# A change to a kernel

A Trainium2 kernel in raw Bass. Each change is traced through the code before it is run; then its result is given, and at the end why.

## The inputs

From the reference program:

~~~python
kernel_name = 'mk_prb_d2_jaxref_r8_6b1a92'
~~~

The reference program's inputs, by name, type and shape:

~~~text
L0_attn_hidden_states: float32 [2, 1024, 256]
L0_attn_W_qkvz: float32 [256, 12288]
L0_attn_W_ba: float32 [256, 64]
L0_attn_conv_w: float32 [8192, 4]
L0_attn_dt_bias: float32 [32]
L0_attn_A_log: float32 [32]
L0_attn_norm_w: float32 [128]
L0_attn_W_out: float32 [4096, 256]
L0_ffn_W_r: float32 [8, 256]
L0_ffn_b_r: float32 [8]
L0_ffn_W1: float32 [1024, 256]
L0_ffn_b1: float32 [1024]
L0_ffn_W2: float32 [256, 1024]
L0_ffn_b2: float32 [256]
L0_ffn_A1: float32 [8, 8, 256]
L0_ffn_B1: float32 [8, 1024, 8]
L0_ffn_A2: float32 [8, 8, 1024]
L0_ffn_B2: float32 [8, 256, 8]
L1_attn_Wq: float32 [16, 256]
L1_attn_Wk: float32 [16, 256]
L1_attn_Wog: float32 [256, 256]
L1_attn_Wig: float32 [256, 256]
L1_attn_Wo: float32 [256, 256]
L1_attn_g_norm_w: float32 [256]
L1_ffn_w_gate: float32 [256, 1024]
L1_ffn_w_up: float32 [256, 1024]
L1_ffn_w_down: float32 [1024, 256]
~~~

## The kernel

This version passes the check below. Parts that the changes do not touch are left out, as marked.

~~~python
from contextlib import ExitStack, contextmanager
import concourse.bass as bass
from concourse import mybir
F32 = mybir.dt.float32
U32 = mybir.dt.uint32
ALU = mybir.AluOpType
ACT = mybir.ActivationFunctionType
AX = mybir.AxisListType
P = 128
B, T, D = 2, 1024, 256
KT = D // P
C = T // P
NT = B * C
HK, HV, DK = 16, 32, 128
U = 4
# ... lines 16 to 22 left out
class Step:
# ... lines 24 to 29 left out
    def at(self, scale=1, add=0):
        return self.count(scale * self.off + add, scale * SLOTS)
    def done(self, back=0):
        return self.at(1, 1 - back)
    def pairs(self, scale=1, add=0):
        return self.count(scale * (self.off // 2) + add, scale * SLOTS // 2)
    def head(self, scale=1, add=0):
        return self.count(scale * (self.off // C) + add, scale * SLOTS // C)
# ... lines 38 to 40 left out
    def back(self, lag):
        return Step(self.i, self.k - lag)
# ... lines 43 to 45 left out
def phase_semaphores(nc):
    held = []
    def new(name):
        held.append(nc.alloc_semaphore(name))
        return held[-1]
    yield new
    nc.clear_and_free_semaphores(held)
    nc.all_engine_barrier()
def masks(nc, ctx):
# ... lines 55 to 61 left out
    made = ctx.enter_context(nc.semaphore("masks_made"))
# ... lines 63 to 78 left out
def delta_rule(nc, ins, m, acc, xn, xnT, gates):
    S_P, S_S, S_F, S_L, S_D, S_E = 0, 1, 2, 5, 6, 7
    RING = 4
    with ExitStack() as ctx:
# ... lines 83 to 102 left out
        N = [sb(f"N{r}", [P, U, P]) for r in range(RING)]
        attn = [sb(f"attn{r}", [P, U, P]) for r in range(RING)]
        kd = [sb(f"kd{r}", [P, U, P]) for r in range(RING)]
        vb = [sb(f"vb{r}", [P, U, P]) for r in range(RING)]
        Tp = [sb(f"Tp{r}", [P, 2, U, 64]) for r in range(2)]
        Wp = [sb(f"Wp{r}", [P, 2, U, 64]) for r in range(2)]
        Wf = sb("Wf", [P, U, P])
# ... lines 110 to 117 left out
        Xs64 = sb("Xs64", [P, U, 64])
        S = sb("S", [P, U, P])
# ... lines 120 to 128 left out
        bank = [ctx.enter_context(nc.psum_tensor(f"bank{i}", [P, 512], F32)) for i in range(8)]
        bU = [b[:].rearrange("p (u n) -> p u n", u=U) for b in bank]
        bB = [b[:].rearrange("p (b n) -> p b n", b=B) for b in bank]
        bH = [b[:, 0:256].rearrange("p (u n) -> p u n", u=U) for b in bank]
        bG = [b[:, 256:512].rearrange("p (u n) -> p u n", u=U) for b in bank]
# ... lines 134 to 148 left out
        (x16_mm, w1_mm, w2_mm, w3_mm, x64_mm, w64_mm) = (ev(n) for n in (
            "x16_mm", "w1_mm", "w2_mm", "w3_mm", "x64_mm", "w64_mm"))
        (xs_rdy, w1_rdy, w2_rdy, w3_rdy, t64_rdy, xs64_rdy, w64_rdy) = (ev(n) for n in (
            "xs_rdy", "w1_rdy", "w2_rdy", "w3_rdy", "t64_rdy", "xs64_rdy", "w64_rdy"))
# ... lines 153 to 177 left out
        def ends(eng, s, sem, t, back=0):
            if s.i is None:
                wait(eng, sem, min(t.done(back), STEPS))
        def held(eng, val):
            if not isinstance(val, int):
                eng.to_reg(val)
            return val
        def wait(eng, sem, val):
            if not (isinstance(val, int) and val <= 0):
                eng.wait_ge(sem, val)
# ... lines 188 to 193 left out
        with nc.Block() as block:
            @block.sync
            def _(sp):
# ... lines 197 to 205 left out
                def weights(s):
# ... lines 207 to 209 left out
                    if t.c == 0:
                        free = held(sp, t.at(1, -1))
# ... lines 212 to 218 left out
                    if t.c == 1:
                        free = held(sp, t.at(1, -1))
# ... lines 221 to 225 left out
                    if t.c == 5:
                        free = held(sp, t.at(1, -5))
# ... lines 228 to 230 left out
                    if t.c == 7:
                        free = held(sp, t.at(1, -7))
# ... lines 233 to 235 left out
                def base_out(s):
# ... lines 237 to 239 left out
                    rows, made, before, sent, solved = (held(sp, v) for v in (
                        t.pairs(ROWS, ROWS), t.pairs(1, 1), t.pairs(32), t.pairs(16, 16), t.at(1, -2)))
# ... lines 242 to 244 left out
                    wait(sp, t_in, before)
# ... lines 246 to 249 left out
                    wait(sp, w_in, before)
# ... lines 251 to 262 left out
                def dump(s):
# ... lines 264 to 266 left out
                    made, read, sent, free = (held(sp, v) for v in (t.done(), t.pairs(16), t.at(16, 16), t.pairs()))
# ... lines 268 to 270 left out
                    sp.dma_start(units(nd, U * (t.c % 2), U), N[t.c % RING][:]).then_inc(n_out, 16)
# ... lines 272 to 284 left out
            def _(pool):
                pool.memset(conv[0][:], 0.0).then_inc(setup, 1)
                pool.memset(S[:], 0.0)
                pool.memset(Wf[:], 0.0)
# ... lines 289 to 313 left out
                def derive(s):
# ... lines 315 to 318 left out
                    made, free = held(pool, t.done()), held(pool, t.done(6))
# ... lines 320 to 367 left out
                def base_start(t):
                    read, sent = held(pool, t.pairs(16, 16)), held(pool, t.pairs(16))
# ... lines 370 to 376 left out
                    pool.wait_ge(base_in, t.pairs(2, 1))
                    pool.memset(Tb[:].rearrange("p i c -> p (i c)")[:, ::17], 1.0).then_inc(base_in, 1)
                    pool.wait_ge(base_in, t.pairs(2, 2))
                def base_row(t, j):
                    tmp = btmp[:, 0:(15 - j) * j].rearrange("p (i c) -> p i c", c=j)
                    if j > 1:
                        pool.wait_ge(row_rdy, t.pairs(ROWS, j - 1))
# ... lines 384 to 386 left out
                    pool.wait_ge(tmp_rdy, t.pairs(ROWS, j))
# ... lines 388 to 395 left out
                def base_rest(s):
# ... lines 397 to 400 left out
                        base_row(t, j)
                    pool.wait_ge(m["made"], 2)
                    pool.wait_ge(row_rdy, t.pairs(ROWS, ROWS))
                    pool.tensor_copy(Wb[:], Tb[:].rearrange("p i c -> p c i")).then_inc(base_rdy, 1)
                def norm_scale(s):
                    c = last_chunk(s, S_E + 1)
                    if c is None or c >= C:
                        return
                    two = slice(2 * c, 2 * c + 2)
                    pool.wait_ge(ln_mv, c + 1)
                    pool.tensor_scalar(lrs[:, two], lmv[:, two, 1], LN_EPS, None, ALU.add).then_inc(ln_ve, 1)
                    pool.wait_ge(ln_ve, c + 1)
                    pool.tensor_tensor(lrs[:, two], lrs[:, two], mhalf[:, 0:2], ALU.pow).then_inc(ln_rs, 1)
                def body(s):
                    derive(s)
                    causal(s)
                    halo(s)
                    base_rest(s)
                    step_gates(s)
                    out_scale(s)
                    base_first(s)
                    norm_scale(s)
                pipeline(pool, body)
            @block.tensor
            def _(pe):
                pe.wait_ge(setup, 4)
                def state_in(s):
                    t = s.back(S_D)
                    if not t.live:
                        return
                    wait(pe, S_rdy, t.done(1))
                    wait(pe, gT_rdy, t.done(2))
                    ends(pe, s, o_rdy, t, 1)
                    for j, done in enumerate((ks_mm, qs_mm)):
                        for b in range(B):
                            i = pe.matmul(bB[6 + j][:, b], chunk(kq_of(t), t, j, b),
                                          S[:, 2 * b:2 * b + 2, :].rearrange("p v n -> p (v n)"), start=True, stop=True)
                        i.then_inc(done, 1)
                def x16(s):
                    t = s.back(S_L)
# ... lines 441 to 450 stand in the diff
                    i.then_inc(x16_mm, 1)
                def w1(s):
                    t = s.back(S_L)
                    if not t.live:
                        return
                    W = Wp[t.c // 2 % 2][:, t.c % 2]
                    loaded, before, done = held(pe, t.pairs(32, 32)), held(pe, t.done(1)), held(pe, t.done())
# ... lines 458 to 464 stand in the diff
                    i.then_inc(w1_mm, 1)
                def w2(s):
                    t = s.back(S_L)
                    if not t.live:
                        return
                    done = held(pe, t.done())
                    pe.wait_ge(m["made"], 2)
                    wait(pe, w1_rdy, done)
                    for u in range(U):
                        for h in (slice(0, 64), slice(64, P)):
                            i = pe.matmul(bH[5][h, u], Xs[h, u, :], Wk[0][h, u, :], start=True, stop=True)
                    i.then_inc(w2_mm, 1)
                def w3(s):
                    t = s.back(S_L)
                    if not t.live:
                        return
                    done = held(pe, t.done())
                    pe.wait_ge(m["made"], 2)
                    wait(pe, w2_rdy, done)
                    for u in range(U):
                        pe.matmul(bG[4][0:64, u], Wk[1][0:64, u, :], Xs[0:64, u, :], start=True, stop=True)
                    for u in range(U):
                        for h in (slice(0, 64), slice(64, P)):
# ... lines 488 to 502 stand in the diff
                    if not t.live:
# ... lines 504 to 513 stand in the diff
                    if not t.live:
                        return
                    y = kq_of(t)
                    wait(pe, y_rdy, t.pairs(2, 1))
                    wait(pe, kd_rdy, t.done(1))
                    for j in range(2):
                        for b in range(B):
                            i = pe.transpose(bU[2][:, 2 * j + b], chunk(y, t, j, b), m["ident"][:])
                    i.then_inc(kq_tp, 1)
                    wait(pe, N_rdy, t.done(1))
                    wait(pe, attn_rdy, t.done(1))
                    for b in range(B):
                        i = pe.matmul(bB[3][:, b], chunk(y, t, 0, b), y[:, :, b, (t.c % 2) * P:(t.c % 2 + 1) * P],
                                      start=True, stop=True)
                    i.then_inc(gram_mm, 1)
                    pe.wait_ge(gtri_rdy, t.done())
                    wait(pe, zz_rdy, t.done(4))
                    ends(pe, s, araw_rdy, t, -1)
                    pe.matmul(bank[1][:], m["gt"][:], gtri[:].rearrange("p u n -> p (u n)"), start=True,
                              stop=True).then_inc(dt_mm, 1)
                def values(s):
                    t = s.back(S_F)
                    if not t.live:
                        return
                    wait(pe, y_rdy, t.pairs(2, 2))
                    wait(pe, acc_rdy, t.done(6))
                    ends(pe, s, braw_rdy, t, -1)
                    for b in range(B):
                        for v in range(2):
                            i = pe.transpose(bU[0][:, 2 * b + v], chunk(yv, t, v, b), m["ident"][:])
                    i.then_inc(v_tp, 1)
                def project(s, j):
                    t = s.back(S_P)
                    if not t.live:
                        return
                    w = wv if t.c % 2 else wkq
                    if t.c % 2:
                        pe.wait_ge(wv_in, t.head(32, 32))
                    else:
                        pe.wait_ge(wkq_in, t.head(64, 64))
                    if j:
                        wait(pe, vb_rdy, t.done(2))
                        ends(pe, s, braw_rdy, t, 1)
                    else:
                        wait(pe, exp_rdy, t.done(2))
                        ends(pe, s, araw_rdy, t, 1)
                    q = t.c // 2
                    for k in range(KT):
                        i = pe.matmul(bank[1 - j][:], w[:, k, j * P:(j + 1) * P],
                                      xnT[:, k, q * 512:(q + 1) * 512].rearrange("p (c b n) -> p b c n", c=2, b=B),
                                      start=(k == 0), stop=(k == KT - 1))
                    i.then_inc(pb_mm if j else pa_mm, 1)
                def zproj(s):
                    t = s.back(S_L)
# ... lines 568 to 570 left out
                    wait(pe, araw_rdy, min(t.done(-S_L), STEPS) if t.i is None else t.done(-S_L))
                    ends(pe, s, exp_rdy, t, S_F - S_L)
# ... lines 573 to 579 left out
                def solve(s):
# ... lines 581 to 584 left out
                    pe.wait_ge(w64_rdy, t.done())
                    for u in range(U):
                        i = pe.matmul(bU[6][:, u], Wf[:, u, :], R[:, u, :], start=True, stop=True)
                    i.then_inc(u_mm, 1)
                def apply(s):
# ... lines 590 to 593 left out
                    pe.wait_ge(oq_rdy, t.done())
                    for u in range(U):
                        i = pe.matmul(bU[7][:, u], kd[t.c % RING][:, u, :], Us[:, u, :], start=True, stop=True)
                    i.then_inc(up_mm, 1)
                    for u in range(U):
                        i = pe.matmul(bU[6][:, u], attn[t.c % RING][:, u, :], Us[:, u, :], start=True, stop=True)
                    i.then_inc(au_mm, 1)
                def gated_tp(s):
                    t = s.back(S_E)
                    if not t.live:
                        return
                    pe.wait_ge(gatn_rdy, t.done())
                    wait(pe, o_rdy, min(t.done(-1), STEPS) if t.i is None else t.done(-1))
                    for u in range(U):
                        i = pe.transpose(bU[6][:, u], gatn[:, u, :], m["ident"][:])
                    i.then_inc(g_tp, 1)
                def project_out(s):
                    t = s.back(S_E)
                    if not t.live:
                        return
                    pe.wait_ge(gT_rdy, t.done())
                    wait(pe, wo_in, t.head(16, 16))
                    wait(pe, braw_rdy, min(t.done(-S_E), STEPS) if t.i is None else t.done(-S_E))
                    ends(pe, s, vb_rdy, t, S_F - S_E)
                    ends(pe, s, acc_rdy, t, 1)
                    for h in range(2):
                        for v in range(2):
                            i = pe.matmul(bB[0][:, h], gT[:, 2 * h + v, :], wout[:, v, :], start=(v == 0), stop=(v == 1))
                    i.then_inc(out_mm, 1)
                def norm_tp(s):
                    c = last_chunk(s, S_E + 3)
                    if c is None or c >= C:
                        return
                    pe.wait_ge(ln_xn, c + 1)
                    pe.wait_ge(kd_rdy, STEPS)
                    if c:
                        pe.wait_ge(ln_out, c)
                    for k in range(KT):
                        for h in range(2):
                            i = pe.transpose(bU[2][:, 2 * k + h], xn[:, 2 * c + h, k * P:(k + 1) * P], m["ident"][:])
# ... lines 634 to 651 stand in the diff
                    norm_tp(s)
                pipeline(pe, body)
            @block.scalar
            def _(act):
                act.wait_ge(setup, 4)
                act.wait_ge(nw_in, 16)
                def silu(s):
                    t = s.back(S_S)
                    if not t.live:
                        return
                    wait(act, tap_a[0], t.done())
                    wait(act, tap_b[0], t.done())
                    if t.c % 2:
                        wait(act, v_tp, t.at(1, -1))
                    else:
                        wait(act, qs_mm, t.at(1, -6))
                    y = yv if t.c % 2 else kq_of(t)
                    act.activation(y[:], conv[t.c % 2][:], ACT.Tanh, scale=0.5).then_inc(tanh_rdy, 1)
                def ztanh(s):
                    t = s.back(S_D)
                    if not t.live:
                        return
                    act.wait_ge(z_mm, t.done())
                    wait(act, gat_rdy, t.done(1))
                    act.activation(zz[:], bB[1], ACT.Tanh, scale=0.5).then_inc(zt_rdy, 1)
                def from_state(s):
                    t = s.back(S_D)
                    if not t.live:
                        return
                    act.wait_ge(qs_mm, t.done())
                    wait(act, o_rdy, t.done(1))
                    for u in range(U):
                        i = act.activation(oq[:, u, :], bU[7][:, u], ACT.Copy, scale=gs[t.c][:, GAM, u:u + 1])
                    i.then_inc(oq_rdy, 1)
                def norms(s):
                    t = s.back(S_F)
                    if not t.live:
                        return
                    act.wait_ge(kq_tp, t.done())
                    for q in range(4):
# ... lines 692 to 698 left out
                    wait(act, N_rdy, t.done(1))
                    wait(act, attn_rdy, t.done(1))
                    act.activation(ET[:], bU[1], ACT.Exp).then_inc(exp_rdy, 1)
                def kdec(s):
                    t = s.back(S_F)
                    if not t.live:
                        return
                    act.wait_ge(gs_rdy, t.done())
                    wait(act, up_mm, t.done(RING))
                    for u in range(U):
                        i = act.activation(kd[t.c % RING][:, u, :], bU[2][:, u // 2], ACT.Copy, scale=gs[t.c][:, DEC, u:u + 1])
                    i.then_inc(kd_rdy, 1)
                def vscale(s):
                    t = s.back(S_F)
                    if not t.live:
                        return
                    act.wait_ge(v_tp, t.done())
                    act.wait_ge(der_rdy, t.done())
                    wait(act, R_rdy, t.done(RING))
                    for u in range(U):
                        i = act.activation(vb[t.c % RING][:, u, :], bU[0][:, u], ACT.Copy,
                                           scale=ty[t.c][:, VS, u // 2:u // 2 + 1])
                    i.then_inc(vb_rdy, 1)
                def squares(s):
                    t = s.back(S_D)
                    if not t.live:
                        return
                    act.wait_ge(gat_rdy, t.done())
                    for u in range(U):
                        i = act.activation(junkg[:, u, :], gat[:, u, :], ACT.Square, accum_out=ty[t.c][:, SSG, u:u + 1])
                    i.then_inc(ssg_rdy, 1)
                def evac(s, j):
                    t = s.back(S_P)
                    if not t.live:
                        return
                    h = t.c % 2
                    act.wait_ge(pb_mm if j else pa_mm, t.done())
                    act.wait_ge(halo_rdy, t.done())
                    wait(act, y_rdy, t.done(2))
                    act.activation(raw[h][:, j, :, 3:], bB[1 - j], ACT.Copy)
# ... lines 739 to 749 stand in the diff
                        return
                    act.wait_ge(g_tp, t.done())
                    for b in range(B):
                        i = act.activation(gT[:].rearrange("p (h v) (b n) -> p b v h n", h=2, b=B)[:, b],
                                           bank[6][:, 256 * b:256 * b + 256].rearrange("p (v h n) -> p v h n", v=2, h=2),
                                           ACT.Copy, scale=nw[:, 0:1])
                    i.then_inc(gT_rdy, 1)
                def normed(s):
                    t = s.back(S_E)
                    if not t.live:
                        return
                    act.wait_ge(sc_rdy, t.done())
                    for u in range(U):
                        i = act.activation(gatn[:, u, :], gat[:, u, :], ACT.Copy, scale=ty[t.c][:, SC, u:u + 1])
                    i.then_inc(gatn_rdy, 1)
                def norm_ev(s):
                    c = last_chunk(s, S_E + 3)
                    if c is None or c >= C:
                        return
                    act.wait_ge(ln_tp, c + 1)
                    act.activation(xnT[:, :, 256 * c:256 * c + 256], bank[2][:].rearrange("p (k n) -> p k n", k=KT),
                                   ACT.Copy).then_inc(ln_out, 1)
                def body(s):
# ... lines 773 to 787 stand in the diff
            @block.vector
            def _(dve):
                dve.wait_ge(setup, 4)
                for h in (slice(0, 64), slice(64, P)):
                    i = dve.tensor_copy(mkP[h], mkX[h, h])
                i.then_inc(setup, 1)
                dve.wait_ge(setup, 5)
                def add_w64(s):
                    t = s.back(S_D)
# ... lines 797 to 803 stand in the diff
                        return
                    dve.wait_ge(out_mm, t.done())
                    a = acc[:, 2 * t.c:2 * t.c + 2, :].rearrange("p b d -> p (b d)")
                    dve.tensor_tensor(a, a, bank[0][:], ALU.add).then_inc(acc_rdy, 1)
                def norm_stats(s):
                    c = last_chunk(s, S_E + 1)
                    if c is None or c >= C:
                        return
                    dve.wait_ge(acc_rdy, STEPS - C + c + 1)
                    for n in (2 * c, 2 * c + 1):
                        i = dve.bn_stats(lst[:, n, :], acc[:, n, :])
                    i.then_inc(ln_st, 1)
                    dve.wait_ge(ln_st, c + 1)
                    for n in (2 * c, 2 * c + 1):
                        i = dve.bn_aggr(lmv[:, n, :], lst[:, n, :])
                    i.then_inc(ln_mv, 1)
                def norm_apply(s):
                    c = last_chunk(s, S_E + 2)
                    if c is None or c >= C:
                        return
                    dve.wait_ge(ln_rs, c + 1)
                    for n in (2 * c, 2 * c + 1):
                        i = dve.tensor_scalar(xn[:, n, :], acc[:, n, :], lmv[:, n:n + 1, 0], lrs[:, n:n + 1],
                                              ALU.subtract, ALU.mult)
                    i.then_inc(ln_xn, 1)
                def rhs(s):
                    t = s.back(S_D)
                    if not t.live:
                        return
                    dve.wait_ge(ks_mm, t.done())
                    dve.wait_ge(vb_rdy, t.done())
                    wait(dve, u_mm, t.done(1))
                    for u in range(U):
                        i = dve.scalar_tensor_tensor(out=R[:, u, :], in0=bU[6][:, u], scalar=gs[t.c][:, NGAM, u:u + 1],
                                                     in1=vb[t.c % RING][:, u, :], op0=ALU.mult, op1=ALU.add)
                    i.then_inc(R_rdy, 1)
                def gate(s):
                    t = s.back(S_D)
                    if not t.live:
                        return
# ... lines 844 to 846 left out
                def xev16(s):
                    t = s.back(S_L)
# ... lines 849 to 852 left out
                    dve.tensor_tensor(Xs[:], bH[5], mkP[:].unsqueeze(1).broadcast_to([P, U, 64]), ALU.mult
                                      ).then_inc(xs_rdy, 1)
                def add_w1(s):
                    t = s.back(S_L)
# ... lines 857 to 859 left out
                    dve.tensor_tensor(Wk[0][:], Wp[t.c // 2 % 2][:, t.c % 2], bH[4], ALU.add).then_inc(w1_rdy, 1)
                def add_w2(s):
                    t = s.back(S_L)
                    if not t.live:
                        return
                    dve.wait_ge(w2_mm, t.done())
                    dve.tensor_tensor(Wk[1][:], Wp[t.c // 2 % 2][:, t.c % 2], bH[5], ALU.add).then_inc(w2_rdy, 1)
                def add_w3(s):
                    t = s.back(S_L)
                    if not t.live:
                        return
                    W, T = Wp[t.c // 2 % 2], Tp[t.c // 2 % 2][0:64, t.c % 2]
                    dve.wait_ge(w3_mm, t.done())
                    dve.tensor_tensor(T, T, bG[4][0:64], ALU.add).then_inc(t64_rdy, 1)
                    wait(dve, u_mm, t.done(1))
                    for h in (slice(0, 64), slice(64, P)):
                        i = dve.tensor_tensor(Wf[h, :, h], W[h, t.c % 2], bH[4][h], ALU.add)
                    i.then_inc(w3_rdy, 1)
# ... lines 878 to 886 left out
                def uscale(s):
                    t = s.back(S_D)
                    if not t.live:
                        return
                    dve.wait_ge(u_mm, t.done())
                    wait(dve, au_mm, t.done(1))
                    dve.tensor_tensor(Us[:], bU[6], ty[t.c][:, CC, :].unsqueeze(2).broadcast_to([P, U, P]),
                                      ALU.mult).then_inc(Us_rdy, 1)
                def strict(s):
# ... lines 896 to 901 left out
                    wait(dve, x64_mm, t.done(RING))
                    wait(dve, n_out, t.at(16, 16 - 16 * RING))
                    for u in range(U):
                        i = dve.scalar_tensor_tensor(out=N[t.c % RING][:, u, :], in0=ET[:, u, :],
# ... lines 906 to 908 left out
                def attention(s):
# ... lines 910 to 913 left out
                    wait(dve, au_mm, t.done(RING))
                    for b in range(B):
                        i = dve.tensor_tensor(attn[t.c % RING][:, 2 * b:2 * b + 2, :], ET[:, 2 * b:2 * b + 2, :],
                                              bB[3][:, b, P:].unsqueeze(1).broadcast_to([P, 2, P]), ALU.mult)
                    i.then_inc(attn_rdy, 1)
                def update(s):
                    t = s.back(S_D)
                    if not t.live:
                        return
                    dve.wait_ge(up_mm, t.done())
                    for u in range(U):
                        i = dve.scalar_tensor_tensor(out=S[:, u, :], in0=S[:, u, :], scalar=gs[t.c][:, GLAST, u:u + 1],
                                                     in1=bU[7][:, u], op0=ALU.mult, op1=ALU.add)
                    i.then_inc(S_rdy, 1)
                def output(s):
                    t = s.back(S_D)
                    if not t.live:
                        return
                    dve.wait_ge(au_mm, t.done())
                    dve.wait_ge(oq_rdy, t.done())
                    wait(dve, gatn_rdy, t.done(1))
                    dve.tensor_tensor(gat[:], oq[:], bU[6], ALU.add).then_inc(o_rdy, 1)
                    dve.wait_ge(o_rdy, t.done())
                    dve.wait_ge(zz_rdy, t.done())
                    dve.tensor_tensor(gat[:].rearrange("p u n -> p (u n)"), gat[:].rearrange("p u n -> p (u n)"),
                                      zz[:].rearrange("p b n -> p (b n)"), ALU.mult).then_inc(gat_rdy, 1)
                def taps(s, j):
                    t = s.back(S_P)
                    if not t.live:
                        return
                    h = t.c % 2
                    cw = cv if h else ckq
                    done = tap_b if j else tap_a
                    dve.wait_ge(braw_rdy if j else araw_rdy, t.done())
                    for k in (2, 1, 0):
                        if k < 2:
                            dve.wait_ge(done[k + 1], t.done())
                        dve.scalar_tensor_tensor(out=conv[h][:, j], in0=raw[h][:, j, :, k:k + 256],
                                                 scalar=cw[:, j, k:k + 1], in1=conv[h][:, j], op0=ALU.mult,
                                                 op1=ALU.add).then_inc(done[k], 1)
# ... lines 954 to 972 stand in the diff
                pipeline(dve, body)
E8, RK, FFN = 8, 8, 1024
ER, FT = E8 * RK, FFN // P
GA = ER + E8
def routed_tiles(nc, ctx):
    sb = lambda n, sh, d=F32: ctx.enter_context(nc.sbuf_tensor(n, sh, d))
    return {
        "w1T": sb("w1T", [P, KT, FFN]), "w2A": sb("w2A", [P, FT, D + ER]), "b1c": sb("b1c", [P, FT]),
        "b2r": sb("b2r", [P, D]), "b1a": sb("b1a", [P, FFN]), "b1d": sb("b1d", [P, FFN]), "b2m": sb("b2m", [P, D]),
        "topw": sb("f_topw", [P, NT]), "wsum": sb("f_ws", [P, NT]), "sel": sb("f_sel", [P, NT, 2, E8]),
        "z1T": sb("f_z1T", [P, NT * P]), "rb": sb("f_rb", [P, NT * P]),
        "xnS": sb("xnS", [P, KT, NT * P]),
        "wba": sb("wba", [P, KT, 4 * HK]), "dtb": sb("dtb", [P, HV]), "alog": sb("alog", [P, HV]),
    }
def front(nc, ins, m, l2, r, x, xn, xnT):
    xnS = r["xnS"]
    w1T, w2A, b1c, b2r, b1a, b1d, b2m, topw, wsum, sel, z1T, rb = (r[k] for k in (
        "w1T", "w2A", "b1c", "b2r", "b1a", "b1d", "b2m", "topw", "wsum", "sel", "z1T", "rb"))
    OUT = ("Wog", "Wig", "Wo")
    with ExitStack() as ctx:
        tmp = lambda n, sh, d=F32: ctx.enter_context(nc.sbuf_tensor(n, sh, d))
        sem = ctx.enter_context(phase_semaphores(nc))
        w1 = tmp("w1", [P, FT, D])
        w2 = tmp("w2", [P, KT, FFN])
        a1 = tmp("a1", [ER, D])
        a2 = tmp("a2", [ER, FFN])
        wr = tmp("wr", [E8, D])
        b1s = tmp("b1s", [FT, P])
        brr = tmp("brr", [P, E8])
        b1l = tmp("b1l", [P, E8, FT, RK])
        b2l = tmp("b2l", [P, E8, KT, RK])
        b1w = tmp("b1w", [P, FT, 2, ER])
        b2w = tmp("b2w", [P, KT, 2, ER])
        wqk = tmp("wqk", [32, D])
        ww = {k: tmp("w_" + k, [P, KT, D]) for k in OUT}
        arT = tmp("arT", [P, KT, GA])
        ii = tmp("iota_i", [P, E8], mybir.dt.int32)
        iota = tmp("iota_e", [P, E8])
        sameb = tmp("sameb", [P, P])
        stats = tmp("ln_stats", [P, NT, 6])
# ... lines 1013 to 1027 left out
        x_in, low_in, small_in, w1_in, w2_in, out_in, rest_in = (sem("in_" + n) for n in (
            "x", "low", "small", "w1", "w2", "out", "rest"))
# ... lines 1030 to 1036 left out
        with nc.Block() as block:
            @block.sync
            def _(sp):
# ... lines 1040 to 1049 left out
                sp.dma_start(w1[:], ins["L0_ffn_W1"].rearrange("(t p) d -> p t d", p=P)).then_inc(w1_in, 16)
                sp.dma_start(w2[:], ins["L0_ffn_W2"].rearrange("(t p) f -> p t f", p=P)).then_inc(w2_in, 16)
# ... lines 1052 to 1103 left out
            def _(pe):
# ... lines 1105 to 1124 left out
                def first(g, k, h):
                    t = bank(g)
                    pe.wait_ge(w1_in, 16)
                    for q in range(4):
                        i = pe.transpose(t[:, q * P:(q + 1) * P], w1[:, 4 * h + q, k * P:(k + 1) * P], m["ident"][:])
                    i.then_inc(group_tp, 1)
                def second(g, k, h):
                    t = bank(g)
                    pe.wait_ge(w2_in, 32)
                    for q in range(4):
                        i = pe.transpose(t[:, q * P:(q + 1) * P], w2[:, k, (4 * h + q) * P:(4 * h + q + 1) * P], m["ident"][:])
# ... lines 1136 to 1190 left out
            def _(act):
# ... lines 1192 to 1196 left out
                act.activation(arT[:], t[:, 0:KT * GA].rearrange("p (k n) -> p k n", k=KT), ACT.Copy)
                act.activation(l2["wqkT"][:], t[:, 160:224].rearrange("p (k n) -> p k n", k=KT), ACT.Copy)
                act.activation(b1c[:], t[:, 224:232], ACT.Copy).then_inc(group_out, 1)
                for h in range(2):
                    t = quad(bank(G_LOW + h))
                    into = lambda b, rows: b[rows, :].rearrange("p (n t) -> p t n", t=FT)[:, 4 * h:4 * h + 4]
                    act.activation(into(b1a, slice(0, ER)), t[0:ER], ACT.Copy)
                    act.activation(into(b1d, slice(0, ER)), t[0:ER], ACT.Copy, scale=-1.0)
                    act.activation(into(b1d, slice(ER, P)), t[ER:P], ACT.Copy).then_inc(group_out, 1)
                t = bank(G_LOW + 2)
                act.activation(b2m[:].rearrange("p (n t) -> p t n", t=KT), t[:, 0:D].rearrange("p (t n) -> p t n", t=KT),
                               ACT.Copy).then_inc(group_out, 1)
                for k in range(KT):
                    for h in range(2):
                        t = bank(G_W1 + 2 * k + h)
                        act.activation(w1T[:, k, 512 * h:512 * h + 512], t[:], ACT.Copy).then_inc(group_out, 1)
                for k in range(KT):
                    for h in range(2):
                        t = bank(G_W2 + 2 * k + h)
                        act.activation(w2A[:, 4 * h:4 * h + 4, k * P:(k + 1) * P], quad(t), ACT.Copy).then_inc(group_out, 1)
                t = bank(G_W2 + 4)
                act.activation(w2A[:, :, D:], t[:].rearrange("p (f n) -> p f n", f=FT), ACT.Copy).then_inc(group_out, 1)
                for j, k in enumerate(OUT):
                    t = bank(G_OUT + j)
                    act.activation(l2["wT"][k][:].rearrange("p c n -> p (c n)"), t[:], ACT.Copy).then_inc(group_out, 1)
                for j in range(NQ):
                    for k in range(KT):
                        t = bank(G_XN + KT * j + k)
                        act.activation(xnS[:, k, 512 * j:512 * j + 512], t[:], ACT.Copy).then_inc(group_out, 1)
                act.wait_ge(r_dve, 3)
                act.activation(pr[:], lg[:], ACT.Exp).then_inc(r_exp, 1)
                for j in range(NQ):
                    t = bank(G_Z1 + j)
                    act.activation(z1T[:, 512 * j:512 * j + 512], t[:], ACT.Copy, scale=2.0).then_inc(group_out, 1)
                for j in range(NQ):
                    t = bank(G_END + j)
                    act.activation(rb[:, 512 * j:512 * j + 512], t[:], ACT.Copy).then_inc(group_out, 1)
# ... lines 1234 to 1302 left out
def routed_loop(nc, ins, m, r, x, xn, xnT, gates):
    w1T, w2A, b1c, b2r, b1a, b1d, b2m, topw, wsum, sel, z1T, rb, wba, dtb, alog, xnS = (r[k] for k in (
        "w1T", "w2A", "b1c", "b2r", "b1a", "b1d", "b2m", "topw", "wsum", "sel", "z1T", "rb", "wba", "dtb", "alog", "xnS"))
    with ExitStack() as ctx:
# ... lines 1307 to 1334 left out
        with nc.Block() as block:
# ... lines 1336 to 1404 left out
            def _(act):
                def first(g):
# ... lines 1407 to 1415 left out
                    act.activation(hb[s % 2][:, f, :], psH[:, g % 3, :], ACT.Copy).then_inc(base_rdy, 1)
# ... lines 1417 to 1426 left out
                act.activation(gth[:], ba.rearrange("p n (h q) -> p n h q", q=4)[:, :, :, 0:2], ACT.Tanh, scale=0.5)
# ... lines 1428 to 1431 left out
                act.activation(l1[:], ab[:], ACT.Exp, scale=-1.0).then_inc(act_rdy, 1)
# ... lines 1433 to 1533 left out
def second_layer(nc, ins, m, l2, x, xn, xnT, out):
    DQ, H2 = 16, 64
    F, FT = 1024, 8
    with ExitStack() as ctx:
# ... lines 1538 to 1546 left out
        with ExitStack() as c2:
            tmp = lambda n, sh: c2.enter_context(nc.sbuf_tensor(n, sh, F32))
# ... lines 1549 to 1559 left out
            with nc.Block() as block:
# ... lines 1561 to 1583 left out
                def _(a):
                    a.wait_ge(dve_s, 2)
                    a.activation(q[:], q[:], ACT.Exp)
                    a.activation(k[:], k[:], ACT.Tanh, scale=0.5).then_inc(act_s, 1)
# ... lines 1588 to 1593 left out
                    a.activation(ex[:, 0], v(0), ACT.Exp, scale=-1.0)
                    a.activation(ex[:, 1], v(0), ACT.Exp)
                    a.activation(ex[:, 2], v(1), ACT.Exp, scale=-1.0)
                    a.activation(ex[:, 3], v(2), ACT.Exp, scale=-1.0).then_inc(act_s, 1)
                    a.wait_ge(pe_s, 3)
                    a.activation(GL[:], psg[0:2 * DQ, 0:NT], ACT.Exp, scale=-1.0).then_inc(act_s, 1)
# ... lines 1600 to 1631 left out
        at = sb("at", [P, P])
        S = sb("a_S", [2 * DQ, D])
# ... lines 1634 to 1642 left out
        on = [sb(f"a_on{r}", [P, D]) for r in range(2)]
# ... lines 1644 to 1655 left out
        bG = [ctx.enter_context(nc.psum_tensor(f"t_G{i}", [P, 512], F32)) for i in range(2)]
        bU, bH, bY, bT, bA, bO = (ctx.enter_context(nc.psum_tensor("t_" + i, [P, 512], F32)) for i in (
            "U", "H", "Y", "T", "A", "O"))
# ... lines 1659 to 1665 left out
        a_rdy, c_rdy, w_rdy, w2_rdy, w3_rdy, k_rdy, hs_rdy = (sem("sp_" + n) for n in (
            "a_rdy", "c_rdy", "w_rdy", "w2_rdy", "w3_rdy", "k_rdy", "hs_rdy"))
# ... lines 1668 to 1671 left out
        def wait(eng, s, val):
            if val > 0:
                eng.wait_ge(s, val)
        with nc.Block() as block:
# ... lines 1676 to 1695 left out
            def _(pe):
# ... lines 1697 to 1704 left out
                def gate(n, i):
                    wait(pe, hg_rdy[i], n)
                    for c in range(KT):
                        k = pe.matmul(bG[i][:], xnT[:, c, n * P:(n + 1) * P], wg[:, c, i * 512:(i + 1) * 512],
# ... lines 1709 to 1748 left out
                def hidden_tp(n, i):
# ... lines 1750 to 1754 left out
                    for t in range(4):
                        f = 4 * i + t
                        k = pe.transpose(bH[:, t * P:(t + 1) * P], h2[n % 2][:, f * P:(f + 1) * P], m["ident"][:])
# ... lines 1758 to 1790 left out
            def _(s):
                s.wait_ge(init, 1)
                def tanh_out(n):
                    s.wait_ge(go_mm, n + 1)
                    wait(s, sg_rdy, n)
                    s.activation(tho[:], bO[:, 0:D], ACT.Tanh, scale=0.5).then_inc(tho_rdy, 1)
                def final_ev(n):
                    s.wait_ge(f_tp, n + 1)
                    wait(s, y_mm, n)
                    s.activation(fT[:].rearrange("p c n -> p (c n)"), bT[:, 0:D], ACT.Copy).then_inc(fT_rdy, 1)
                def tanh(n, i):
                    s.wait_ge(g_mm[i], n + 1)
                    wait(s, hg_rdy[i], n)
                    s.activation(th[:, i, :], bG[i][:], ACT.Tanh, scale=0.5).then_inc(th_rdy[i], 1)
                def rows_ev(n):
# ... lines 1806 to 1808 left out
                    s.activation(qmT[:], bT[0:DQ, 0:P], ACT.Copy)
                    s.activation(kmT[:], bT[0:DQ, P:2 * P], ACT.Copy)
                    s.activation(qBT[:], bT[0:2 * DQ, 2 * P:3 * P], ACT.Copy).then_inc(t_rdy, 1)
                def o_ev(n):
                    s.wait_ge(o_mm, n + 1)
                    wait(s, on_rdy, n - 1)
                    s.activation(os_[n % 2][:], bO[:, 0:D], ACT.Copy).then_inc(o_rdy, 1)
                    wait(s, s1_rdy, n - 1)
                    s.activation(sq[:], bO[:, 0:D], ACT.Square, accum_out=ss[n % 2][:, 0:1]).then_inc(ss_rdy, 1)
                def o_tev(n):
                    s.wait_ge(oT_tp, n + 1)
                    wait(s, go_mm, n)
                    s.activation(oT[:].rearrange("p c n -> p (c n)"), bT[:, 0:D], ACT.Copy).then_inc(oT_rdy, 1)
# ... lines 1822 to 1826 left out
                def hidden_ev(n, i):
                    s.wait_ge(h_tp[i], n + 1)
                    wait(s, y_mm, n - 1)
                    s.activation(hT[n % 2][:, 4 * i:4 * i + 4, :].rearrange("p t n -> p (t n)"), bH[:],
                                 ACT.Copy).then_inc(hTa_rdy[i], 1)
# ... lines 1832 to 1850 left out
            def _(v):
# ... lines 1852 to 1874 left out
                def hidden(n, i):
                    v.wait_ge(th_rdy[i], n + 1)
                    wait(v, h_rdy[i], n)
                    v.scalar_tensor_tensor(out=hg[:, i, :], in0=th[:, i, :], scalar=1.0, in1=bG[i][:], op0=ALU.add,
# ... lines 1879 to 1893 left out
                def sparsify(n):
                    v.wait_ge(a_rdy, 2 * n + 2)
                    wait(v, w3_rdy, n)
# ... lines 1897 to 1907 left out
                    v.tensor_tensor(wins[:, :, 3:4], wins[:, :, 3:4], d3[:], ALU.subtract).then_inc(w3_rdy, 1)
                    v.wait_ge(w3_rdy, n + 1)
# ... lines 1910 to 1980 left out
_OUT = (B, T, D)
# ... lines 1982 to 1996 left out
~~~

## The check

Each version is built for the chip and then run in the instruction-level simulator with its race detector on. The run must end, and the outputs must be finite and agree with the reference within bounds. A version can fail by a data race, a semaphore race, a deadlock, NaN or inf, wrong values, a read of memory that it has not written, or a refusal by the build. The simulator fills memory that was never written with NaN and refuses most reads of bytes that still belong to an earlier tile.

## Change 1, to the kernel above

~~~diff
--- before.py
+++ after.py
@@ -441,10 +441,9 @@
                     if not t.live:
                         return
                     T, Nt = Tp[t.c // 2 % 2][:, t.c % 2], N[t.c % RING]
-                    loaded, before = held(pe, t.pairs(32, 32)), held(pe, t.done(1))
+                    loaded = held(pe, t.pairs(32, 32))
                     pe.wait_ge(m["made"], 2)
                     wait(pe, t_in, loaded)
-                    wait(pe, xs64_rdy, before)
                     for u in range(U):
                         for h in (slice(0, 64), slice(64, P)):
                             i = pe.matmul(bH[5][h, u], Nt[h, u, h], T[h, u, :], start=True, stop=True)
@@ -458,7 +457,7 @@
                     pe.wait_ge(m["made"], 2)
                     wait(pe, w_in, loaded)
                     wait(pe, xs_rdy, done)
-                    wait(pe, w64_rdy, before)
+                    wait(pe, xs64_rdy, before)
                     for u in range(U):
                         for h in (slice(0, 64), slice(64, P)):
                             i = pe.matmul(bH[4][h, u], Xs[h, u, :], W[h, u, :], start=True, stop=True)
@@ -488,15 +487,16 @@
                             i = pe.matmul(bH[4][h, u], Xs[h, u, :], Wk[1][h, u, :], start=True, stop=True)
                     i.then_inc(w3_mm, 1)
                 def x64(s):
-                    t = s.back(S_L)
+                    t = s.back(S_L + 1)
                     if not t.live:
                         return
                     T = Tp[t.c // 2 % 2][:, t.c % 2]
                     done = held(pe, t.done())
                     pe.wait_ge(m["made"], 2)
                     wait(pe, t64_rdy, done)
+                    wait(pe, w3_rdy, done)
                     for u in range(U):
-                        i = pe.matmul(bH[5][64:, u], N[t.c % RING][0:64, u, 64:], T[0:64, u, :], start=True, stop=True)
+                        i = pe.matmul(bG[4][64:, u], N[t.c % RING][0:64, u, 64:], T[0:64, u, :], start=True, stop=True)
                     i.then_inc(x64_mm, 1)
                 def w64(s):
                     t = s.back(S_L + 1)
@@ -504,10 +504,9 @@
                         return
                     done = held(pe, t.done())
                     pe.wait_ge(m["made"], 2)
-                    wait(pe, w3_rdy, done)
                     wait(pe, xs64_rdy, done)
                     for u in range(U):
-                        i = pe.matmul(bH[4][0:64, u], Xs64[64:, u, :], Wf[64:, u, 64:], start=True, stop=True)
+                        i = pe.matmul(bG[5][0:64, u], Xs64[64:, u, :], Wf[64:, u, 64:], start=True, stop=True)
                     i.then_inc(w64_mm, 1)
                 def front(s):
                     t = s.back(S_F)
@@ -634,18 +633,18 @@
                     i.then_inc(ln_tp, 1)
                 def body(s):
                     state_in(s)
-                    w64(s)
+                    x64(s)
                     x16(s)
                     front(s)
+                    w1(s)
+                    w64(s)
+                    project(s, 0)
                     solve(s)
-                    w1(s)
+                    w2(s)
+                    values(s)
                     apply(s)
-                    values(s)
-                    w2(s)
-                    project(s, 0)
+                    project(s, 1)
                     w3(s)
-                    project(s, 1)
-                    x64(s)
                     gated_tp(s)
                     zproj(s)
                     project_out(s)
@@ -739,11 +738,11 @@
                     act.activation(conv[h][:, j], bB[1 - j], ACT.Copy,
                                    scale=(cv if h else ckq)[:, j, 3:4]).then_inc(braw_rdy if j else araw_rdy, 1)
                 def xev64(s):
-                    t = s.back(S_L)
+                    t = s.back(S_L + 1)
                     if not t.live:
                         return
                     act.wait_ge(x64_mm, t.done())
-                    act.activation(Xs64[64:], bH[5][64:], ACT.Copy, scale=-1.0).then_inc(xs64_rdy, 1)
+                    act.activation(Xs64[64:], bG[4][64:], ACT.Copy, scale=-1.0).then_inc(xs64_rdy, 1)
                 def gtev(s):
                     t = s.back(S_E)
                     if not t.live:
@@ -773,15 +772,15 @@
                     silu(s)
                     ztanh(s)
                     from_state(s)
+                    xev64(s)
                     norms(s)
                     expo(s)
                     normed(s)
+                    evac(s, 0)
+                    vscale(s)
                     kdec(s)
-                    vscale(s)
-                    evac(s, 0)
+                    evac(s, 1)
                     squares(s)
-                    evac(s, 1)
-                    xev64(s)
                     gtev(s)
                     norm_ev(s)
                 pipeline(act, body)
@@ -797,7 +796,7 @@
                     if not t.live:
                         return
                     dve.wait_ge(w64_mm, t.done())
-                    dve.tensor_copy(Wf[0:64, :, 64:], bH[4][0:64]).then_inc(w64_rdy, 1)
+                    dve.tensor_copy(Wf[0:64, :, 64:], bG[5][0:64]).then_inc(w64_rdy, 1)
                 def accumulate(s):
                     t = s.back(S_E + 1)
                     if not t.live:
@@ -954,19 +953,19 @@
                 def body(s):
                     accumulate(s)
                     rhs(s)
-                    add_w64(s)
                     gate(s)
                     xev16(s)
                     silu(s)
-                    uscale(s)
+                    add_w64(s)
                     add_w1(s)
                     strict(s)
+                    uscale(s)
+                    add_w2(s)
                     update(s)
-                    add_w2(s)
                     output(s)
-                    add_w3(s)
                     attention(s)
                     taps(s, 0)
+                    add_w3(s)
                     taps(s, 1)
                     norm_apply(s)
                     norm_stats(s)
~~~

### Trace

1. The hunks, in order.
 - x16: drops `before` and the wait on `xs64_rdy`. It still writes bH[5] (bank 5, columns 0:256).
 - w1: replaces the wait `w64_rdy >= before` with `xs64_rdy >= before`. It writes bH[4].
 - x64: lag 5 becomes 6, `w3_rdy` is added, and the output moves from bH[5][64:] to bG[4][64:].
 - w64: drops `w3_rdy`; output moves from bH[4][0:64] to bG[5][0:64].
 - PE body: reordered.
 - xev64: lag 6, reads bG[4][64:]. ACT body: reordered.
 - add_w64: reads bG[5][0:64]. DVE body: reordered, with add_w3 now between the two taps.

2. Names for a middle trip s=20: a=15 is the chunk at lag 5, b=14 at lag 6, f=18 at lag 2, d=12 at lag 8. `done(k)` is off+1-k. PE now runs state_in(14), x64(14), x16(15), front(18), w1(15), w64(14), project(20,0), solve(14), w2(15), values(18), apply(14), project(20,1), w3(15), then the tail.

3. x16: may it overwrite bank 5 without its old wait? Earlier readers are xev16(14), add_w2(14) and add_w64(13). x64(14), ahead on the same queue, waits `w3_rdy >= 15`. add_w3(14) follows add_w2(14) on DVE, and w3(14) had itself waited `w2_rdy`. add_w64(13) was awaited by solve(13) through `w64_rdy`. ACT no longer reads bank 5 for xev64. At s=5, x64 is not live and x16(0) has no predecessor. Closed.

4. w1 writes all quadrants of bank 4. The ACT reader of that bank is xev64(14). w1(15) has before=15, and `xs64_rdy >= 15` means chunk 14 was read out. DVE's last reader, add_w3(14), was awaited by x64(14). At a=0, before is 0 and the wait is skipped rightly. The dropped `w64_rdy` guarded bH[4], which w64 has left; W and Xs, read by w1, are not written by add_w64.

5. x64 writes bank 4, partitions 64 up. Could DVE still be reading bank 4? add_w3(14) reads bG[4][0:64] and later bH[4], both before `then_inc(w3_rdy, 1)`. The new `wait(pe, w3_rdy, done)` with done=15 covers both. The PE order behind it has x16 in bank 5 and front in banks 1 to 3, while ACT reads bank 4, so no collision follows.

6. w64 writes bG[5][0:64]. Is DVE reading bank 5 then? xev16(15) reads bH[5]; w1(15), one place earlier, waited `xs_rdy >= 16`. add_w2(15) waits `w2_mm`, issued later. add_w64(14) reads bank 5 after `w64_mm`; the next PE write to bank 5 is w2(15), behind solve(14), which waits `w64_rdy >= 15`. The bank is free. w64 and the earlier x16 use different row tiles of one bank, but the `xs_rdy` wait separates them. Every matmul of the solver shown has start=True and stop=True, so clearing the bank's bits loses no partial sum.

7. w64's operands: Wf[64:, :, 64:] is written by add_w3(14), and x64(14), earlier on PE, waited for it. Xs64 comes from xev64(14) by `xs64_rdy >= 15`. The next write of Xs64 waits `x64_mm` of chunk 15; that matmul follows w64(14), and the Trainium skill's TensorE page states that matmuls complete in program order. Wf's diagonal is rewritten by add_w3(15) after `u_mm >= 15`, which is solve(14). The corner written by add_w64(14) was last read by solve(13), before w64(14) on PE.

8. N has four slots and x64 reads it one step later. strict(18) writes slot 2, the slot of chunk 14, and waits `x64_mm >= 18-3 = 15`. x64(14) stands near the front of the same PE step and needs only step-19 values, so the wait is both enough and meetable.

9. Tp has two pair slots. base_out's wait using `solved` is left out. For pair p, if its base result depends on N of chunk 2p+1, as the dump path indicates, that strict already waited `x64_mm >= 2p-2`, covering chunk 2p-3, the last reader of pair p-2. Later lag therefore opens no visible hole; add_w3, Wp's last reader, precedes x64 of its chunk.

10. Is there a wait cycle in step 20? ACT: silu(19) uses step-19 taps; ztanh and from_state use z_mm and state_in; xev64(14) uses x64; norms(18) and expo(18) use front. front's `zz_rdy` wait, done(4)=15, is chunk 14; gate's body is left out, but it stands right after rhs(14), which uses state_in(14), an old vb and u_mm(13). Then xev16 releases w1, xev64 releases w64, expo releases project 0.

11. DVE: silu, add_w64(14) frees solve; add_w1(15) frees w2; strict(18) needs front, expo and x64; uscale(14) needs solve. values(18) needs y and acc_rdy >= 13, chunk 12, from accumulate at the start of this DVE step. apply needs oq and Us, then update and output run. output's `gatn_rdy >= 14` is normed(13), right after expo on ACT. attention(18) needs `au_mm >= 15`, given by apply(14). No cycle so far.

12. evac(20,0) now precedes vscale; it needs project 0, halo and `y_rdy >= 19`, none from vscale. vscale needs v_tp(18) and `R_rdy >= 15`, from rhs(14). project 1 then gets `vb_rdy >= 19`. kdec needs `up_mm >= 15`, from apply(14), which precedes project 1. evac 1 follows. add_w3(15), between the taps, needs w3(15); w3 stands behind project 1, which needs nothing from add_w3 or taps 1. squares needs output(14), ahead of add_w3. gtev and project_out follow. This also closes.

13. Banks 0 and 1 after the reorder: dt(18) is read by expo before project 0 by `exp_rdy >= 19`; zproj waits `araw_rdy >= 21`. v_tp(18) is read by vscale before project 1; project_out waits `braw_rdy >= 21`. The next step's values stand behind that. At the edges the `ends` waits name the same chunks, and values still precedes project 1.

14. Xs, Wk[0], Wk[1]: xev16(16), add_w1(16) and add_w2(16) each wait a matmul issued after the last reader of the old data (w3(15), w2(15), w3(15)). Lines 849-852 and 857-859 are left out, but the change does not touch them. Tail: x64 at lag 6 ends before the existing lags 7 and 8, so the epilogue reaches it. Operand partitions (64 rows in, 64 out, 64 columns per unit) are as before.

15. No fault was found. The riskiest new access is x64 writing bank 4 beside DVE and ACT readers; `wait(pe, w3_rdy, done)` before it and `wait(pe, xs64_rdy, before)` in w1 after it close both sides. The remaining doubt is the left-out pool and SP waits. Forecast: it passes.

Verdict before the run: it passes the check (chance of passing: 89 in 100).

### Result

The version passed the check. It also gave the right result on a Trainium2 chip.

## Why change 1 passed

A near version failed with a data race:

~~~text
PsumBankConflict: PSUM bank conflict (core 0): PE WRITE(bank4) and the earlier PE WRITE(bank4) both use PSUM bank 4, partitions 0-31, and nothing orders them: the earlier instruction is PE instruction #739 and engine PE is only synchronized with PE instructions through #728. PSUM collision: two Tensor Engine matmuls from different row tiles (stationary operands at SBUF partitions 64 and 0, tiling mode 64x64) write the same PSUM bank quadrant (partitions 0-63 and 0-63) without ordering. The PE array runs different row tiles of one tiling mode concurrently; on trn2 this is NRT error 1004 (PSUM_COLLISION) at 4 or more fp32 columns per matmul and silently wrong sums at 1-2 columns.
[cut]
~~~

From that version to this one:

~~~diff
--- before.py
+++ after.py
@@ -454,8 +454,9 @@
                         return
                     W = Wp[t.c // 2 % 2][:, t.c % 2]
-                    loaded, done = held(pe, t.pairs(32, 32)), held(pe, t.done())
+                    loaded, before, done = held(pe, t.pairs(32, 32)), held(pe, t.done(1)), held(pe, t.done())
                     pe.wait_ge(m["made"], 2)
                     wait(pe, w_in, loaded)
                     wait(pe, xs_rdy, done)
+                    wait(pe, xs64_rdy, before)
                     for u in range(U):
                         for h in (slice(0, 64), slice(64, P)):
@@ -506,5 +507,5 @@
                     wait(pe, xs64_rdy, done)
                     for u in range(U):
-                        i = pe.matmul(bG[4][0:64, u], Xs64[64:, u, :], Wf[64:, u, 64:], start=True, stop=True)
+                        i = pe.matmul(bG[5][0:64, u], Xs64[64:, u, :], Wf[64:, u, 64:], start=True, stop=True)
                     i.then_inc(w64_mm, 1)
                 def front(s):
@@ -636,6 +637,6 @@
                     x16(s)
                     front(s)
+                    w1(s)
                     w64(s)
-                    w1(s)
                     project(s, 0)
                     solve(s)
@@ -796,5 +797,5 @@
                         return
                     dve.wait_ge(w64_mm, t.done())
-                    dve.tensor_copy(Wf[0:64, :, 64:], bG[4][0:64]).then_inc(w64_rdy, 1)
+                    dve.tensor_copy(Wf[0:64, :, 64:], bG[5][0:64]).then_inc(w64_rdy, 1)
                 def accumulate(s):
                     t = s.back(S_E + 1)
~~~

The easiest place to break was two stretches of TensorE matmuls from different row tiles writing the same bank and quadrants. The rule is in the message and in the Trainium skill's PSUM page.

In the near version `w64` (stationary `Xs64[64:]`, output `bG[4][0:64]`) stood directly before `w1`. The first half of `w1` uses `Xs[0:64]` and writes `bH[4][0:64]`. Its waits, `w_in` and `xs_rdy`, prove only that `x16` is complete. The likely pair is therefore `w1` against `w64`, and the ids fit: if waits take no id, 7 matmuls and transposes of `front` plus 4 of `w64` separate #728 from #739.

The passing version puts `w64` in `bG[5][0:64]`, after `w1`. The earlier row-tile-0 writes there are those of `x16`, completed by `wait(pe, xs_rdy, done)` in `w1`. The next ones, in `w2`, follow `solve`, which waits `w64_rdy`.

Since `w1` now precedes `w64`, it no longer inherits that function's `xs64_rdy` wait. Its own `wait(pe, xs64_rdy, before)` keeps its upper half (row tile 64) behind `x64` (row tile 0), both in bank 4, partitions 64-127. `wait(pe, w3_rdy, done)` likewise separates `w3` from `x64`.

The trace in hindsight. The forecast was right. Step 6 decided it: it named the two row tiles in bank 5 and closed them with `xs_rdy` and `w64_rdy`. Steps 4 and 5 cite the right waits but test bank 4 only against DVE and ACT readers; the row-tile pairs `x64` with `w1` and `w3` with `x64` are not named, though the same waits order them. Steps 9, 10 and 14 rest partly on left-out lines (`base_out`, `gate`, `xev16` and `add_w1`), and step 15 left pool and SP waits open. The simulator pass settles those doubts for the checker, and the chip run gave the right result.

To carry over. When 64-row matmuls are reordered or moved between PSUM banks, list for each bank and quadrant the row tile of every successive TensorE write, and find a completion wait or an explicit drain between any two of one tiling mode that differ.
